# Ordering of the message eviction between the Vector and Scalar engines in the GNN layer of a raw Bass attention + GNN kernel

A Trainium2 kernel in raw Bass, reviewed for correctness before it was run.

## The reference

~~~python
import numpy as np
import jax
import jax.numpy as jnp
def _softmax(x, axis=-1):
    return jax.nn.softmax(x, axis=axis)
def _gelu(x):
    return jax.nn.gelu(x, approximate=True)
def _silu(x):
    return jax.nn.silu(x)
def _sigmoid(x):
    return jax.nn.sigmoid(x)
def _layernorm(x, axis=-1, eps=1e-05):
    m = jnp.mean(x, axis=axis, keepdims=True)
    v = jnp.var(x, axis=axis, keepdims=True)
    return (x - m) / jnp.sqrt(v + eps)
def _scatter_add(tgt, idx, src, axis=0):
    return tgt.at[idx].add(src)
def _segment_sum(src, seg, n):
    return jax.ops.segment_sum(src, seg, n)
kernel_name = 'mk_adj_preln_d2_adj_r2_5ba231'
def setup_inputs(seed: int=0):
    np.random.seed(seed)
    _w = jnp.asarray
    def _rec_inputs():
        import jax
        import jax.numpy as jnp
        _gk = jax.random.key(seed)
        x = -0.0002928 + 1 * jax.random.normal(jax.random.fold_in(_gk, 1), (8, 1024, 256), jnp.float32)
        _a = jax.random.bernoulli(jax.random.fold_in(_gk, 2), 0.00195312, (1024, 1024))
        _a = jnp.logical_or(_a, jnp.swapaxes(_a, -1, -2))
        _a = jnp.logical_or(_a, jnp.eye(1024, dtype=bool))
        adj = _a.astype(jnp.int32)
        return (x, adj)
    x, adj = _rec_inputs()
    def _L0_gnn_setup():
        import jax, jax.numpy as jnp
        import numpy as np
        D_MODEL = 256
        NUM_HEADS = 8
        D_HEAD = D_MODEL // NUM_HEADS
        B, N = (4, 1024)
        key = jax.random.key(seed)
        ks = jax.random.split(key, 10)
        s = 1.0 / np.sqrt(D_MODEL)
        inp = {'h': jax.random.normal(ks[0], (B, N, D_MODEL), dtype=jnp.float32), 'adj': jax.random.randint(ks[1], (N, N), 0, 2, dtype=jnp.int32), 'Wq': jax.random.uniform(ks[2], (D_MODEL, D_MODEL), jnp.float32, -s, s), 'bq': jax.random.uniform(ks[3], (D_MODEL,), jnp.float32, -s, s), 'Wk': jax.random.uniform(ks[4], (D_MODEL, D_MODEL), jnp.float32, -s, s), 'bk': jax.random.uniform(ks[5], (D_MODEL,), jnp.float32, -s, s), 'Wv': jax.random.uniform(ks[6], (D_MODEL, D_MODEL), jnp.float32, -s, s), 'bv': jax.random.uniform(ks[7], (D_MODEL,), jnp.float32, -s, s), 'Wo': jax.random.uniform(ks[8], (D_MODEL, D_MODEL), jnp.float32, -s, s), 'bo': jax.random.uniform(ks[9], (D_MODEL,), jnp.float32, -s, s)}
        return inp
    _L0_gnn_all = _L0_gnn_setup()
    _L0_gnn_in = {k: v for k, v in _L0_gnn_all.items() if k in ('Wq', 'bq', 'Wk', 'bk', 'Wv', 'bv', 'Wo', 'bo')}
    del _L0_gnn_all
    def _L1_gnn_setup():
        import jax, jax.numpy as jnp
        import numpy as np
        B, K, DIN, DOUT = (32, 64, 256, 256)
        key = jax.random.key(seed)
        k1, k2, k3, k4 = jax.random.split(key, 4)
        x = jax.random.normal(k1, (B, K, DIN), dtype=jnp.float32)
        adj = jax.random.randint(k2, (K, K), 0, 2, dtype=jnp.int32)
        W = jax.random.normal(k3, (DOUT, 2 * DIN), dtype=jnp.float32) * 0.02
        b = jax.random.normal(k4, (DOUT,), dtype=jnp.float32) * 0.02
        return {'x': x, 'adj': adj, 'W': W, 'b': b}
    _L1_gnn_all = _L1_gnn_setup()
    _L1_gnn_in = {k: v for k, v in _L1_gnn_all.items() if k in ('W', 'b')}
    del _L1_gnn_all
    return {'x': x, 'adj': adj, 'L0_gnn_Wq': _L0_gnn_in['Wq'], 'L0_gnn_bq': _L0_gnn_in['bq'], 'L0_gnn_Wk': _L0_gnn_in['Wk'], 'L0_gnn_bk': _L0_gnn_in['bk'], 'L0_gnn_Wv': _L0_gnn_in['Wv'], 'L0_gnn_bv': _L0_gnn_in['bv'], 'L0_gnn_Wo': _L0_gnn_in['Wo'], 'L0_gnn_bo': _L0_gnn_in['bo'], 'L1_gnn_W': _L1_gnn_in['W'], 'L1_gnn_b': _L1_gnn_in['b']}
def reference(x, adj, L0_gnn_Wq, L0_gnn_bq, L0_gnn_Wk, L0_gnn_bk, L0_gnn_Wv, L0_gnn_bv, L0_gnn_Wo, L0_gnn_bo, L1_gnn_W, L1_gnn_b):
    import jax
    import jax.numpy as jnp
    def _L0_gnn_ref(h, adj, Wq, bq, Wk, bk, Wv, bv, Wo, bo):
        import jax, jax.numpy as jnp
        import numpy as np
        D_MODEL = 256
        NUM_HEADS = 8
        D_HEAD = D_MODEL // NUM_HEADS
        B, N = (4, 1024)
        b, n, _ = h.shape
        def split_heads(x):
            return x.reshape(b, n, NUM_HEADS, D_HEAD).transpose(0, 2, 1, 3)
        q = split_heads(h @ Wq.T + bq)
        k = split_heads(h @ Wk.T + bk)
        v = split_heads(h @ Wv.T + bv)
        scale = 1.0 / np.sqrt(D_HEAD)
        scores = jnp.einsum('bhqd,bhkd->bhqk', q, k) * scale
        mask = (adj == 0)[None, None, :, :]
        scores = jnp.where(mask, -jnp.inf, scores)
        attn = jax.nn.softmax(scores, axis=-1)
        out = jnp.einsum('bhqk,bhkd->bhqd', attn, v)
        out = out.transpose(0, 2, 1, 3).reshape(b, n, D_MODEL)
        return out @ Wo.T + bo
    def _L1_gnn_ref(x, adj, W, b):
        import jax, jax.numpy as jnp
        import numpy as np
        B, K, DIN, DOUT = (32, 64, 256, 256)
        Din = x.shape[-1]
        Wi, Wj = (W[:, :Din], W[:, Din:])
        mi = jnp.einsum('bkd,od->bko', x, Wi)
        mj = jnp.einsum('bkd,od->bko', x, Wj)
        a = adj.astype(x.dtype)
        deg = a.sum(axis=1)
        out = deg[None, :, None] * (mi + b) + jnp.einsum('ij,bjo->bio', a, mj)
        return out
    h = jnp.maximum(_layernorm(x, axis=-1), 0.0)
    x = x + _L0_gnn_ref(h, adj, L0_gnn_Wq, L0_gnn_bq, L0_gnn_Wk, L0_gnn_bk, L0_gnn_Wv, L0_gnn_bv, L0_gnn_Wo, L0_gnn_bo)
    h = jnp.maximum(_layernorm(x, axis=-1), 0.0)
    x = x + _L1_gnn_ref(h, adj, L1_gnn_W, L1_gnn_b)
    return x
_drawn_inputs = setup_inputs
def setup_inputs(seed=0):
    import zlib
    import numpy as np
    out = dict(_drawn_inputs(seed))
    spreads = {}
    factors = {'L0_gnn_Wq': 5.952,
     'L0_gnn_bq': 8.0,
     'L0_gnn_Wk': 5.825,
     'L0_gnn_bk': 8.0,
     'L0_gnn_bv': 2.727}
    for name, (base, spread) in spreads.items():
        noise = np.random.default_rng([zlib.crc32(name.encode()), seed]).standard_normal(out[name].shape)
        drawn = base * np.exp(spread * noise) if base else spread * noise
        out[name] = jnp.asarray(drawn.astype(out[name].dtype))
    for name, factor in factors.items():
        out[name] = (out[name] * factor).astype(out[name].dtype)
    return out
~~~

## The kernel before

This version failed with a data race:

~~~text
PsumBankConflict: PSUM bank conflict (core 0): Activation READ(side_ps) and the earlier DVE READ(side_ps) both use PSUM bank 7, partitions 0-31, and nothing orders them: the earlier instruction is DVE instruction #263 and engine Activation is only synchronized with DVE instructions through #260. Two engines may not access one 2048-byte PSUM bank within the same 32-partition quadrant at the same time, reads included and whether or not their bytes overlap (here partitions 0-127 on DVE and 0-127 on Activation): the bank is one single-ported RAM per partition and the hardware does not arbitrate. On trn2 the NEFF runs to completion and NRT reports TRAINIUM_NC_ERROR_TYPE_PSUM_COLLISION (NRT_EXEC_COMPLETED_WITH_ERR, code 1004), a colliding read can return corrupted data and a colliding Activation or DVE write is mostly dropped; measured for every pairing of a PE write, an Activation read or write and a DVE read or write in one block, clean across quadrants and across banks. Order the two with a semaphore wait, or put them on different banks. (neuron-cc's scheduler fences such pairs, in a pass concourse does not run; Tile serializes the accesses to each PSUM bank.)
[cut]
~~~

~~~python
from contextlib import ExitStack
import concourse.bass as bass
from concourse import mybir
F32 = mybir.dt.float32
F16 = mybir.dt.float16
BF16 = mybir.dt.bfloat16
I32 = mybir.dt.int32
ALU = mybir.AluOpType
ACT = mybir.ActivationFunctionType
AX_X = mybir.AxisListType.X
B, N, D = 8, 1024, 256
HEADS, DH = 8, 32
P = 128
NT = N // P
KC = D // P
GH = P // DH
QB = 4
UNITS = HEADS * NT
BLOCKS = UNITS // 8
W_SCALE = 64.0
SCALE = float(DH) ** -0.5
EPS = 1e-5
NEG = -1e30
WQ, WK, WV, WO, WI = 0, D, 2 * D, 3 * D, 4 * D
W_COLS = 6 * D
TERMS = [(0, 0), (0, 1), (1, 0)]
def unit(u):
    return u // 32, (u // 8) % QB, (u // 2) % GH, u % 2
def gnn_kernel(nc, x, adj, w_t, b_qk, b_v, b_o, b_msg, ident, out):
    with ExitStack() as ctx:
        def sb(name, shape, dt):
            return ctx.enter_context(nc.sbuf_tensor(name, shape, dt))
        def pb(name, shape, dt):
            return ctx.enter_context(nc.psum_tensor(name, shape, dt))
        ident32 = sb("ident32", [P, P], F32)
        ident16 = sb("ident16", [P, P], F16)
        w16 = sb("w16", [P, 2, KC, W_COLS], F16)
        bias_qk = sb("bias_qk", [P, 2, KC], F32)
        bias_v = sb("bias_v", [P, D], F32)
        bias_o = sb("bias_o", [P, D], F32)
        bias_msg = sb("bias_msg", [P, D], F32)
        minus_half = sb("minus_half", [P, 2], F32)
        mask_add = sb("mask_add", [P, NT, N], BF16)
        adj_t = sb("adj_t", [P, NT, N], F16)
        deg = sb("deg", [P, NT], F32)
        q_op = sb("q_op", [P, HEADS, N], F16)
        k_op = sb("k_op", [P, HEADS, N], F16)
        v_op = sb("v_op", [P, KC, NT, P], F32)
        qk_next = sb("qk_next", [P, 2, 2, KC, N], F16)
        v_next = sb("v_next", [P, NT, D], F32)
        probs = sb("probs", [P, 3, N], F32)
        probs_t = sb("probs_t", [P, GH, NT, 2 * P], F32)
        neg_max = sb("neg_max", [P, UNITS], F32)
        row_sum = sb("row_sum", [P, UNITS], F32)
        inv_sum = sb("inv_sum", [P, 2, GH, DH], F32)
        inv_sum_t = sb("inv_sum_t", [P, 2 * P], F32)
        o32 = sb("o32", [P, 2 * P], F32)
        o16 = sb("o16", [P, 2, KC, N], F16)
        x_in = sb("x_in", [P, 2, 2, D], F32)
        x1 = sb("x1", [P, 2, D], F32)
        stats = sb("stats", [P, 16, 6], F32)
        mean_var = sb("mean_var", [P, 16, 2], F32)
        var_eps = sb("var_eps", [P, 16], F32)
        rstd = sb("rstd", [P, 16], F32)
        neg_mean = sb("neg_mean", [P, 16], F32)
        h32 = sb("h32", [P, 2, D], F32)
        h16 = sb("h16", [P, 2, 2, D], F16)
        h_t = sb("h_t", [P, 2, KC, 2 * P], F16)
        qk32 = sb("qk32", [P, 2, KC, 2 * P], F32)
        msg16 = sb("msg16", [P, NT, 2, D], F16)
        self32 = sb("self32", [P, D], F32)
        base = sb("base", [P, NT, D], F32)
        out32 = sb("out32", [P, 2, 2, D], F32)
        adj_raw = probs_t[:, :, :, :].bitcast(I32).rearrange("p h k q -> p (h k q)").rearrange("p (t n) -> p t n", t=NT)
        adj16 = qk32[:, :, :, :].bitcast(F16).rearrange("p a b n -> p (a b n)").rearrange("p (t n) -> p t n", t=2)
        w_raw = probs[:, :, :].rearrange("p a n -> p (a n)").rearrange("p (c n) -> p c n", c=KC)
        s_ps = pb("s_ps", [P, 2, N], F32)
        t_ps = pb("t_ps", [P, 2, 512], F32)
        o_ps = pb("o_ps", [P, 512], F32)
        side_ps = pb("side_ps", [P, 512], F32)
        sems = {}
        def sem(name):
            sems[name] = ctx.enter_context(nc.semaphore(name))
            return sems[name]
        s_const = sem("s_const")
        s_wload = sem("s_wload")
        s_adjload = [sem(f"s_adjload{t}") for t in range(NT)]
        s_id16 = sem("s_id16")
        s_half = sem("s_half")
        s_whi = sem("s_whi")
        s_wlo = sem("s_wlo")
        s_adj16 = sem("s_adj16")
        s_mask = sem("s_mask")
        s_adjtp = sem("s_adjtp")
        s_adjt = sem("s_adjt")
        s_scores = sem("s_scores")
        s_masked = sem("s_masked")
        s_exp = sem("s_exp")
        s_tp = sem("s_tp")
        s_copy0 = sem("s_copy0")
        s_copy1 = sem("s_copy1")
        s_pv = sem("s_pv")
        s_inv = sem("s_inv")
        s_invtp = sem("s_invtp")
        s_invt = sem("s_invt")
        s_o32 = sem("s_o32")
        s_ohi = sem("s_ohi")
        s_olo = sem("s_olo")
        s_x = [sem("s_x0"), sem("s_x1")]
        s_stats = sem("s_stats")
        s_moments = sem("s_moments")
        s_vareps = sem("s_vareps")
        s_rstd = sem("s_rstd")
        s_negmean = sem("s_negmean")
        s_relu = sem("s_relu")
        s_hhi = sem("s_hhi")
        s_hlo = sem("s_hlo")
        s_side = sem("s_side")
        s_ht = sem("s_ht")
        s_qk32 = sem("s_qk32")
        s_qkhi = sem("s_qkhi")
        s_qklo = sem("s_qklo")
        s_v = sem("s_v")
        s_xbias = sem("s_xbias")
        s_x1done = sem("s_x1done")
        s_msghi = sem("s_msghi")
        s_msglo = sem("s_msglo")
        s_self = sem("s_self")
        s_base = sem("s_base")
        s_sums = sem("s_sums")
        s_out = sem("s_out")
        s_stored = sem("s_stored")
        s_op0 = sem("s_op0")
        s_op1 = sem("s_op1")
        data_sems = dict(sems)
        s_arrive = sem("s_arrive")
        go = {e: sem(f"s_go_{e}") for e in ("pe", "act", "dve", "sp")}
        OP_DMAS = 2 * GH * 4 + 1
        x_t = x.rearrange("b (t p) c -> b p t c", p=P)
        out_t = out.rearrange("b (t p) c -> b p t c", p=P)
        FRONT_TOTALS = {
            "s_x0": 32, "s_x1": 32, "s_stats": 8, "s_moments": 8, "s_vareps": 4, "s_rstd": 4, "s_negmean": 4,
            "s_relu": 4, "s_hhi": 4, "s_hlo": 4, "s_side": 16, "s_ht": 4, "s_qk32": 8,
            "s_qkhi": 8, "s_qklo": 8, "s_v": 4, "s_op0": 16 * OP_DMAS,
        }
        SETUP_TOTALS = FRONT_TOTALS | {
            "s_const": 16 * 5, "s_wload": 16, "s_id16": 2, "s_half": 1, "s_whi": 1, "s_wlo": 1, "s_adj16": NT,
            "s_mask": NT, "s_adjtp": NT, "s_adjt": NT,
        } | {f"s_adjload{t}": 16 for t in range(NT)}
        ROUND_TOTALS = FRONT_TOTALS | {
            "s_scores": UNITS, "s_masked": UNITS, "s_exp": UNITS, "s_tp": 2 * UNITS, "s_copy0": UNITS,
            "s_copy1": UNITS, "s_pv": BLOCKS, "s_inv": BLOCKS, "s_invtp": BLOCKS, "s_invt": BLOCKS,
            "s_o32": BLOCKS, "s_ohi": BLOCKS, "s_olo": BLOCKS,
            "s_x0": 64, "s_x1": 64, "s_stats": 16, "s_moments": 16, "s_vareps": 8, "s_rstd": 8, "s_negmean": 8,
            "s_relu": 8, "s_hhi": 8, "s_hlo": 8, "s_side": 32, "s_ht": 8,
            "s_xbias": 4, "s_x1done": 4, "s_msghi": 8, "s_msglo": 8, "s_self": 8, "s_base": 8,
            "s_sums": 4, "s_out": 4, "s_stored": 64, "s_op1": 16 * OP_DMAS,
        }
        STEPS = UNITS + 13
        def pv_step(k):
            return 8 * k + 10
        def front_pair(s, offset):
            n, o = divmod(s - offset, 8)
            return n if o == 0 and 0 <= n < 4 else None
        def tail_pair(s, offset):
            j, o = divmod(s - offset - pv_step(QB), 8)
            return j if o == 0 and 0 <= j < 4 else None
        def block_at(s, offset):
            k, o = divmod(s - offset - 10, 8)
            return k if o == 0 and 0 <= k < BLOCKS else None
        def leave_round(eng, name):
            eng.sem_inc(s_arrive, 1)
            eng.wait_ge(go[name], 1)
            eng.sem_clear(go[name])
        block = ctx.enter_context(nc.Block())
        @block.sync
        def _(sp):
            def load_front(n, b_next):
                if n >= 2:
                    sp.wait_ge(s_relu, n - 1)
                sp.dma_start(x_in[:, n % 2, :, :], x_pair(b_next, n)).then_inc(s_x[n % 2], 16)
            def x_pair(b, n):
                return x_t[bass.ds(b, 1), :, 2 * n:2 * n + 2, :].rearrange("b p t c -> p (b t) c")
            def load_tail(j, b):
                n = QB + j
                if j < 2:
                    sp.wait_ge(s_relu, n - 1)
                else:
                    sp.wait_ge(s_x1done, j - 1)
                sp.dma_start(x_in[:, n % 2, :, :], x_pair(b, j)).then_inc(s_x[n % 2], 16)
            def move_operands(g, done):
                for h in range(GH):
                    rows = slice(DH * h, DH * h + DH)
                    for r, (q_part, k_part) in enumerate([(0, 0), (0, 1), (1, 0), (1, 1)]):
                        to = slice(DH * r, DH * r + DH)
                        sp.dma_start(q_op[to, GH * g + h, :], qk_next[rows, 0, q_part, g, :]).then_inc(done, 16)
                        sp.dma_start(k_op[to, GH * g + h, :], qk_next[rows, 1, k_part, g, :]).then_inc(done, 16)
                sp.dma_start(v_op[:, g, :, :], v_next[:, :, P * g:P * g + P]).then_inc(done, 16)
            def move_group0():
                sp.wait_ge(s_qkhi, 8)
                sp.wait_ge(s_qklo, 8)
                sp.wait_ge(s_v, 4)
                move_operands(0, s_op0)
            sp.dma_start(w_raw, w_t.rearrange("(c p) n -> p c n", p=P)).then_inc(s_wload, 16)
            sp.dma_start(ident32[:, :], ident).then_inc(s_const, 16)
            sp.dma_start(bias_qk[:, :, :], b_qk).then_inc(s_const, 16)
            for to, of in ((bias_v, b_v), (bias_o, b_o), (bias_msg, b_msg)):
                sp.dma_start(to[:, :], of.to_broadcast([P, D])).then_inc(s_const, 16)
            load_front(0, 0)
            load_front(1, 0)
            for t in range(NT):
                sp.dma_start(adj_raw[:, t, :], adj[P * t:P * t + P, :]).then_inc(s_adjload[t], 16)
            load_front(2, 0)
            load_front(3, 0)
            move_group0()
            leave_round(sp, "sp")
            with sp.Fori(0, B) as b:
                b_next = (b + 1) % B
                move_operands(1, s_op1)
                for n in range(4):
                    load_front(n, b_next)
                load_tail(0, b)
                load_tail(1, b)
                sp.wait_ge(s_scores, UNITS // 2)
                sp.wait_ge(s_pv, QB)
                move_group0()
                load_tail(2, b)
                load_tail(3, b)
                for i in range(NT // 2):
                    sp.wait_ge(s_out, i + 1)
                    sp.dma_start(out_t[bass.ds(b, 1), :, 2 * i:2 * i + 2, :].rearrange("b p t c -> p (b t) c"),
                                 out32[:, i % 2, :, :]).then_inc(s_stored, 16)
                leave_round(sp, "sp")
        @block.tensor
        def _(pe):
            def adj_transposes(t):
                pe.wait_ge(s_adj16, t + 1)
                if t >= 2:
                    pe.wait_ge(s_adjt, t - 1)
                bank = t_ps[:, t % 2, :].bitcast(F16)
                for j in range(NT):
                    mm = pe.transpose(bank[:, P * j:P * j + P], adj16[:, t % 2, P * j:P * j + P], ident16[:, :])
                mm.then_inc(s_adjtp, 1)
            def scores(u):
                g, qb, hh, qt = unit(u)
                if u >= 2:
                    pe.wait_ge(s_masked, u - 1)
                if u == UNITS // 2:
                    pe.wait_ge(s_op1, 16 * OP_DMAS)
                h = GH * g + hh
                at = (2 * qb + qt) * P
                for c in range(2):
                    mm = pe.matmul(s_ps[:, u % 2, 512 * c:512 * c + 512], q_op[:, h, at:at + P],
                                   k_op[:, h, 512 * c:512 * c + 512], start=True, stop=True)
                mm.then_inc(s_scores, 1)
            def transposes(u):
                pe.wait_ge(s_exp, u + 1)
                for half in range(2):
                    if u >= 1:
                        pe.wait_ge((s_copy0, s_copy1)[half], u)
                    for j in range(4):
                        k = 4 * half + j
                        mm = pe.transpose(t_ps[:, half, P * j:P * j + P], probs[:, u % 3, P * k:P * k + P],
                                          ident32[:, :])
                    mm.then_inc(s_tp, 1)
            def times_v(k):
                g = k // QB
                pe.wait_ge(s_copy0, 8 * k + 8)
                pe.wait_ge(s_copy1, 8 * k + 8)
                if k >= 1:
                    pe.wait_ge(s_o32, k)
                for t in range(NT):
                    for hh in range(GH):
                        at = slice(DH * hh, DH * hh + DH)
                        mm = pe.matmul(o_ps[at, 0:2 * P], v_op[:, g, t, at], probs_t[:, hh, t, :],
                                       start=(t == 0), stop=(t == NT - 1))
                mm.then_inc(s_pv, 1)
                pe.wait_ge(s_inv, k + 1)
                for qt in range(2):
                    mm = pe.transpose(o_ps[:, 2 * P + P * qt:2 * P + P * qt + P],
                                      inv_sum[:, qt, :, :].rearrange("p h d -> p (h d)"), ident32[:, :])
                mm.then_inc(s_invtp, 1)
            def turn_h(n):
                pe.wait_ge(s_hhi, n + 1)
                pe.wait_ge(s_hlo, n + 1)
                if n >= 4:
                    pe.wait_ge(s_x1done, n - 3)
                elif n >= 1:
                    pe.wait_ge(s_v, n)
                bank = side_ps[:, :].bitcast(F16).rearrange("p (a c n) -> p a c n", a=2, c=KC)
                for part in range(2):
                    for c in range(KC):
                        for t in range(2):
                            mm = pe.transpose(bank[:, part, c, P * t:P * t + P], h16[:, part, t, P * c:P * c + P],
                                              ident16[:, :])
                mm.then_inc(s_side, 1)
            def q_or_k(n, which):
                if which == 0:
                    pe.wait_ge(s_ht, n + 1)
                else:
                    pe.wait_ge(s_qk32, 2 * n + 1)
                for g in range(KC):
                    col = (WQ, WK)[which] + P * g
                    for i, (w_part, h_part) in enumerate(TERMS):
                        for c in range(KC):
                            mm = pe.matmul(side_ps[:, 2 * P * g:2 * P * g + 2 * P], w16[:, w_part, c, col:col + P],
                                           h_t[:, h_part, c, :], start=(i + c == 0), stop=(i == 2 and c == KC - 1))
                mm.then_inc(s_side, 1)
            def v_pair(n):
                pe.wait_ge(s_qk32, 2 * n + 2)
                for t in range(2):
                    for i, (h_part, w_part) in enumerate(TERMS):
                        for c in range(KC):
                            mm = pe.matmul(side_ps[:, D * t:D * t + D], h_t[:, h_part, c, P * t:P * t + P],
                                           w16[:, w_part, c, WV:WV + D], start=(i + c == 0),
                                           stop=(i == 2 and c == KC - 1))
                mm.then_inc(s_side, 1)
            def messages_read(tiles):
                pe.wait_ge(s_msghi, tiles)
                pe.wait_ge(s_msglo, tiles)
            def output_product(j):
                pe.wait_ge(s_ohi, QB + j + 1)
                pe.wait_ge(s_olo, QB + j + 1)
                if j == 0:
                    pe.wait_ge(s_v, 4)
                else:
                    messages_read(2 * j)
                for t in range(2):
                    at = (2 * j + t) * P
                    for i, (o_part, w_part) in enumerate(TERMS):
                        for c in range(KC):
                            mm = pe.matmul(side_ps[:, D * t:D * t + D], o16[:, o_part, c, at:at + P],
                                           w16[:, w_part, c, WO:WO + D], start=(i + c == 0),
                                           stop=(i == 2 and c == KC - 1))
                mm.then_inc(s_side, 1)
            def messages(j, t):
                if t == 0:
                    pe.wait_ge(s_ht, 4 + j + 1)
                else:
                    messages_read(2 * j + 1)
                for i, (h_part, w_part) in enumerate(TERMS):
                    for c in range(KC):
                        mm = pe.matmul(side_ps[:, :], h_t[:, h_part, c, P * t:P * t + P],
                                       w16[:, w_part, c, WI:WI + 2 * D], start=(i + c == 0),
                                       stop=(i == 2 and c == KC - 1))
                mm.then_inc(s_side, 1)
            def neighbour_sums(j_tiles):
                pe.wait_ge(s_msghi, j_tiles[-1] + 1)
                pe.wait_ge(s_msglo, j_tiles[-1] + 1)
                if j_tiles[0] == 0:
                    pe.wait_ge(s_masked, UNITS)
                for i in range(NT):
                    for j in j_tiles:
                        for part in range(2):
                            mm = pe.matmul(s_ps[:, i // 4, D * (i % 4):D * (i % 4) + D], adj_t[:, j, P * i:P * i + P],
                                           msg16[:, j, part, :], start=(j == 0 and part == 0 and i % 2 == 0),
                                           stop=(j == NT - 1 and part == 1), skip_group_check=True)
                    if j_tiles[-1] == NT - 1 and i % 2 == 1:
                        mm.then_inc(s_sums, 1)
            def front(s):
                if (n := front_pair(s, 4)) is not None:
                    turn_h(n)
                if (n := front_pair(s, 5)) is not None:
                    q_or_k(n, 0)
                if (n := front_pair(s, 6)) is not None:
                    q_or_k(n, 1)
                if (n := front_pair(s, 7)) is not None:
                    v_pair(n)
            pe.wait_ge(s_id16, 2)
            pe.wait_ge(s_whi, 1)
            pe.wait_ge(s_wlo, 1)
            for s in range(32):
                front(s)
            for t in range(NT):
                adj_transposes(t)
            leave_round(pe, "pe")
            with pe.Fori(0, B):
                for s in range(STEPS):
                    if s < UNITS:
                        scores(s)
                    if (k := block_at(s, 0)) is not None:
                        times_v(k)
                    if 0 <= s - 2 < UNITS:
                        transposes(s - 2)
                    front(s)
                    if (j := tail_pair(s, 3)) is not None:
                        output_product(j)
                    if (j := tail_pair(s, 6)) is not None:
                        turn_h(4 + j)
                    if (j := tail_pair(s, 7)) is not None:
                        messages(j, 0)
                    if (j := tail_pair(s, 8)) is not None:
                        messages(j, 1)
                    if s == UNITS + 6:
                        neighbour_sums(range(0, 6))
                neighbour_sums(range(6, 8))
                leave_round(pe, "pe")
        @block.scalar
        def _(act):
            def exponentials(u):
                act.wait_ge(s_masked, u + 1)
                nc.scalar.activation(probs[:, u % 3, :], probs[:, u % 3, :], ACT.Exp, bias=neg_max[:, u:u + 1],
                                     scale=-1.0, accum_out=row_sum[:, u:u + 1]).then_inc(s_exp, 1)
            def copy_half(u):
                _, _, hh, qt = unit(u)
                act.wait_ge(s_tp, 2 * u + 1)
                nc.scalar.copy(probs_t[:, hh, 0:4, P * qt:P * qt + P],
                               t_ps[:, 0, :].rearrange("p (k q) -> p k q", k=4)).then_inc(s_copy0, 1)
            def copy_inverse(k):
                act.wait_ge(s_invtp, k + 1)
                if k >= 1:
                    act.wait_ge(s_o32, k)
                nc.scalar.copy(inv_sum_t[:, :], o_ps[:, 2 * P:4 * P]).then_inc(s_invt, 1)
            def relu(n):
                act.wait_ge(s_negmean, n + 1)
                if n >= 1:
                    act.wait_ge(s_hhi, n)
                    act.wait_ge(s_hlo, n)
                source = x_in[:, n % 2, :, :] if n < 4 else x1[:, :, :]
                for t in range(2):
                    i = 2 * n + t
                    op = nc.scalar.activation(h32[:, t, :], source[:, t, :], ACT.Relu, bias=neg_mean[:, i:i + 1],
                                              scale=rstd[:, i:i + 1])
                op.then_inc(s_relu, 1)
            def copy_h_t(n):
                i = 4 * n if n < 4 else 4 * n + 1
                act.wait_ge(s_side, i + 1)
                nc.scalar.copy(h_t[:, :, :, :].rearrange("p a c n -> p (a c n)"),
                               side_ps[:, :].bitcast(F16)).then_inc(s_ht, 1)
            def evict_qk(n, which):
                act.wait_ge(s_side, 4 * n + 2 + which)
                if n >= 1:
                    act.wait_ge(s_qkhi, 2 * n - 1 + which)
                    act.wait_ge(s_qklo, 2 * n - 1 + which)
                for g in range(KC):
                    op = nc.scalar.activation(qk32[:, which, g, :], side_ps[:, 2 * P * g:2 * P * g + 2 * P],
                                              ACT.Identity, bias=bias_qk[:, which, g:g + 1],
                                              scale=(SCALE if which == 0 else 1.0) / W_SCALE)
                op.then_inc(s_qk32, 1)
            def message_hi(j, t):
                act.wait_ge(s_side, 16 + 4 * j + 3 + t)
                nc.scalar.copy(msg16[:, 2 * j + t, 0, :], side_ps[:, D:2 * D]).then_inc(s_msghi, 1)
            def front(s):
                if (n := front_pair(s, 2)) is not None:
                    relu(n)
                if (n := front_pair(s, 4)) is not None:
                    copy_h_t(n)
                if (n := front_pair(s, 5)) is not None:
                    evict_qk(n, 0)
                if (n := front_pair(s, 6)) is not None:
                    evict_qk(n, 1)
            act.wait_ge(s_wload, 16)
            nc.scalar.activation(w16[:, 0, :, :], w_raw, ACT.Copy, scale=W_SCALE).then_inc(s_whi, 1)
            act.wait_ge(s_id16, 2)
            for s in range(32):
                front(s)
            for t in range(NT):
                act.wait_ge(s_adjload[t], 16)
                if t == 0:
                    act.wait_ge(s_qklo, 8)
                    act.wait_ge(s_qkhi, 8)
                if t >= 2:
                    act.wait_ge(s_adjtp, t - 1)
                nc.scalar.activation(adj16[:, t % 2, :], adj_raw[:, t, :], ACT.Copy,
                                     accum_out=deg[:, t:t + 1]).then_inc(s_adj16, 1)
            leave_round(act, "act")
            with act.Fori(0, B):
                for s in range(STEPS):
                    if 0 <= s - 2 < UNITS:
                        copy_half(s - 2)
                    if (k := block_at(s, 0)) is not None:
                        copy_inverse(k)
                    if s < UNITS:
                        exponentials(s)
                    front(s)
                    if (j := tail_pair(s, 4)) is not None:
                        relu(4 + j)
                    if (j := tail_pair(s, 6)) is not None:
                        copy_h_t(4 + j)
                    if (j := tail_pair(s, 7)) is not None:
                        message_hi(j, 0)
                    if (j := tail_pair(s, 8)) is not None:
                        message_hi(j, 1)
                leave_round(act, "act")
        @block.vector
        def _(dve):
            def mask_scores(u):
                _, qb, _, qt = unit(u)
                dve.wait_ge(s_scores, u + 1)
                if u >= 3:
                    dve.wait_ge(s_tp, 2 * (u - 3) + 2)
                nc.vector.tensor_tensor_reduce(
                    out=probs[:, u % 3, :], in0=s_ps[:, u % 2, :], in1=mask_add[:, 2 * qb + qt, :], scale=-1.0,
                    scalar=3e38, op0=ALU.add, op1=ALU.min, accum_out=neg_max[:, u:u + 1]).then_inc(s_masked, 1)
            def copy_half(u):
                _, _, hh, qt = unit(u)
                dve.wait_ge(s_tp, 2 * u + 2)
                nc.vector.tensor_copy(probs_t[:, hh, 4:8, P * qt:P * qt + P],
                                      t_ps[:, 1, :].rearrange("p (k q) -> p k q", k=4)).then_inc(s_copy1, 1)
            def inverse_sums(k):
                dve.wait_ge(s_exp, 8 * k + 8)
                if k >= 1:
                    dve.wait_ge(s_invtp, k)
                sums = row_sum[:, 8 * k:8 * k + 8].rearrange("p (h q) -> p q h", q=2)
                nc.vector.reciprocal(inv_sum[:, :, :, :],
                                     sums[:, :, :, None].to_broadcast([P, 2, GH, DH])).then_inc(s_inv, 1)
            def normalise(k):
                g, qb = divmod(k, QB)
                dve.wait_ge(s_invt, k + 1)
                if k >= 1:
                    dve.wait_ge(s_olo, k)
                nc.vector.tensor_tensor(o32[:, :], o_ps[:, 0:2 * P], inv_sum_t[:, :], ALU.mult).then_inc(s_o32, 1)
                dve.wait_ge(s_o32, k + 1)
                nc.vector.tensor_copy(o16[:, 0, g, 2 * P * qb:2 * P * qb + 2 * P], o32[:, :]).then_inc(s_ohi, 1)
            def statistics(n):
                if n < 4:
                    dve.wait_ge(s_x[n % 2], 16 * (n // 2 + 1))
                source = x_in[:, n % 2, :, :] if n < 4 else x1[:, :, :]
                for t in range(2):
                    i = 2 * n + t
                    nc.vector.bn_stats(stats[:, i, :], source[:, t, :]).then_inc(s_stats, 1)
                for t in range(2):
                    i = 2 * n + t
                    dve.wait_ge(s_stats, i + 1)
                    nc.vector.bn_aggr(mean_var[:, i, :], stats[:, i, :]).then_inc(s_moments, 1)
            def negative_mean(n):
                dve.wait_ge(s_rstd, n + 1)
                nc.vector.scalar_tensor_tensor(
                    out=neg_mean[:, 2 * n:2 * n + 2], in0=mean_var[:, 2 * n:2 * n + 2, 0], scalar=-1.0,
                    in1=rstd[:, 2 * n:2 * n + 2], op0=ALU.mult, op1=ALU.mult).then_inc(s_negmean, 1)
            def h_hi(n):
                dve.wait_ge(s_relu, n + 1)
                if n >= 1:
                    dve.wait_ge(s_side, (4 * n - 3) if n < 5 else 4 * n - 2)
                nc.vector.tensor_copy(h16[:, 0, :, :], h32[:, :, :]).then_inc(s_hhi, 1)
            def qk_hi(n, which):
                dve.wait_ge(s_qk32, 2 * n + which + 1)
                nc.vector.tensor_copy(qk_next[:, which, 0, :, 2 * P * n:2 * P * n + 2 * P],
                                      qk32[:, which, :, :]).then_inc(s_qkhi, 1)
            def evict_v(n):
                dve.wait_ge(s_side, 4 * n + 4)
                nc.vector.scalar_tensor_tensor(
                    out=v_next[:, 2 * n:2 * n + 2, :], in0=side_ps[:, :].rearrange("p (t c) -> p t c", t=2),
                    scalar=1.0 / W_SCALE, in1=bias_v[:, None, :].to_broadcast([P, 2, D]), op0=ALU.mult,
                    op1=ALU.add).then_inc(s_v, 1)
            def first_residual(j):
                dve.wait_ge(s_side, 16 + 4 * j + 1)
                dve.wait_ge(s_xbias, j + 1)
                if j >= 1:
                    dve.wait_ge(s_relu, 4 + j)
                    dve.wait_ge(s_base, 2 * j)
                nc.vector.scalar_tensor_tensor(
                    out=x1[:, :, :], in0=side_ps[:, :].rearrange("p (t c) -> p t c", t=2), scalar=1.0 / W_SCALE,
                    in1=x_in[:, j % 2, :, :], op0=ALU.mult, op1=ALU.add).then_inc(s_x1done, 1)
                dve.wait_ge(s_x1done, j + 1)
            def message_rest(j, t):
                i = 2 * j + t
                dve.wait_ge(s_side, 16 + 4 * j + 3 + t)
                if i >= 1:
                    dve.wait_ge(s_base, i)
                nc.vector.scalar_tensor_tensor(out=self32[:, :], in0=side_ps[:, 0:D], scalar=1.0 / W_SCALE,
                                               in1=bias_msg[:, :], op0=ALU.mult, op1=ALU.add).then_inc(s_self, 1)
                dve.wait_ge(s_msghi, i + 1)
                nc.vector.scalar_tensor_tensor(out=msg16[:, i, 1, :], in0=side_ps[:, D:2 * D], scalar=1.0,
                                               in1=msg16[:, i, 0, :], op0=ALU.mult,
                                               op1=ALU.subtract).then_inc(s_msglo, 1)
                dve.wait_ge(s_self, i + 1)
                nc.vector.scalar_tensor_tensor(out=base[:, i, :], in0=self32[:, :], scalar=deg[:, i:i + 1],
                                               in1=x1[:, t, :], op0=ALU.mult, op1=ALU.add).then_inc(s_base, 1)
            def result(i):
                dve.wait_ge(s_sums, i + 1)
                if i == 0:
                    dve.wait_ge(s_base, NT)
                if i >= 2:
                    dve.wait_ge(s_stored, 16 * (i - 1))
                bank = s_ps[:, i // 2, 512 * (i % 2):512 * (i % 2) + 512].rearrange("p (t c) -> p t c", t=2)
                nc.vector.scalar_tensor_tensor(out=out32[:, i % 2, :, :], in0=bank, scalar=1.0 / W_SCALE,
                                               in1=base[:, 2 * i:2 * i + 2, :], op0=ALU.mult,
                                               op1=ALU.add).then_inc(s_out, 1)
            def front(s):
                if (n := front_pair(s, 0)) is not None:
                    statistics(n)
                if (n := front_pair(s, 1)) is not None:
                    negative_mean(n)
                if (n := front_pair(s, 2)) is not None:
                    h_hi(n)
                if (n := front_pair(s, 5)) is not None:
                    qk_hi(n, 0)
                if (n := front_pair(s, 6)) is not None:
                    qk_hi(n, 1)
                if (n := front_pair(s, 7)) is not None:
                    evict_v(n)
            dve.wait_ge(s_const, 16 * 5)
            nc.vector.tensor_copy(ident16[:, :], ident32[:, :]).then_inc(s_id16, 1)
            nc.vector.tensor_scalar(bias_qk[:, 0, :], bias_qk[:, 0, :], SCALE, None, ALU.mult).then_inc(s_id16, 1)
            dve.wait_ge(s_whi, 1)
            nc.vector.scalar_tensor_tensor(out=w16[:, 1, :, :], in0=w_raw, scalar=W_SCALE, in1=w16[:, 0, :, :],
                                           op0=ALU.mult, op1=ALU.subtract).then_inc(s_wlo, 1)
            for s in range(32):
                front(s)
            for t in range(NT):
                dve.wait_ge(s_adjload[t], 16)
                nc.vector.tensor_scalar(mask_add[:, t, :], adj_raw[:, t, :], 0.0, NEG, ALU.is_equal,
                                        ALU.mult).then_inc(s_mask, 1)
                dve.wait_ge(s_adjtp, t + 1)
                nc.vector.tensor_copy(adj_t[:, :, P * t:P * t + P],
                                      t_ps[:, t % 2, :].bitcast(F16).rearrange("p (j q) -> p j q", j=NT)
                                      ).then_inc(s_adjt, 1)
            leave_round(dve, "dve")
            with dve.Fori(0, B):
                for s in range(STEPS):
                    if s < UNITS:
                        mask_scores(s)
                    if (k := block_at(s, -1)) is not None:
                        inverse_sums(k)
                    if 0 <= s - 2 < UNITS:
                        copy_half(s - 2)
                    if s == 4:
                        dve.wait_ge(s_op1, 16 * OP_DMAS)
                    front(s)
                    if (k := block_at(s, 1)) is not None:
                        normalise(k)
                    if (j := tail_pair(s, 3)) is not None:
                        first_residual(j)
                        statistics(4 + j)
                    if (j := tail_pair(s, 4)) is not None:
                        negative_mean(4 + j)
                    if (j := tail_pair(s, 5)) is not None:
                        h_hi(4 + j)
                    if (j := tail_pair(s, 7)) is not None:
                        message_rest(j, 0)
                    if (j := tail_pair(s, 8)) is not None:
                        message_rest(j, 1)
                for i in range(NT // 2):
                    result(i)
                leave_round(dve, "dve")
        @block.gpsimd
        def _(pool):
            def inverse_deviation(n):
                at = slice(2 * n, 2 * n + 2)
                pool.wait_ge(s_moments, 2 * n + 2)
                nc.gpsimd.tensor_scalar(var_eps[:, at], mean_var[:, at, 1], 1.0, EPS, ALU.mult,
                                        ALU.add).then_inc(s_vareps, 1)
                pool.wait_ge(s_vareps, n + 1)
                nc.gpsimd.tensor_tensor(rstd[:, at], var_eps[:, at], minus_half[:, :], ALU.pow).then_inc(s_rstd, 1)
            def h_lo(n):
                pool.wait_ge(s_hhi, n + 1)
                nc.gpsimd.tensor_tensor(h16[:, 1, :, :], h32[:, :, :], h16[:, 0, :, :],
                                        ALU.subtract).then_inc(s_hlo, 1)
            def qk_lo(n, which):
                at = slice(2 * P * n, 2 * P * n + 2 * P)
                pool.wait_ge(s_qkhi, 2 * n + which + 1)
                nc.gpsimd.tensor_tensor(qk_next[:, which, 1, :, at], qk32[:, which, :, :],
                                        qk_next[:, which, 0, :, at], ALU.subtract).then_inc(s_qklo, 1)
            def o_lo(k):
                g, qb = divmod(k, QB)
                at = slice(2 * P * qb, 2 * P * qb + 2 * P)
                pool.wait_ge(s_ohi, k + 1)
                nc.gpsimd.tensor_tensor(o16[:, 1, g, at], o32[:, :], o16[:, 0, g, at],
                                        ALU.subtract).then_inc(s_olo, 1)
            def x_bias(j):
                n = 4 + j
                pool.wait_ge(s_x[n % 2], 16 * (n // 2 + 1))
                for t in range(2):
                    op = nc.gpsimd.tensor_tensor(x_in[:, n % 2, t, :], x_in[:, n % 2, t, :], bias_o[:, :], ALU.add)
                op.then_inc(s_xbias, 1)
            def front(s):
                if (n := front_pair(s, 0)) is not None:
                    inverse_deviation(n)
                if (n := front_pair(s, 2)) is not None:
                    h_lo(n)
                if (n := front_pair(s, 5)) is not None:
                    qk_lo(n, 0)
                if (n := front_pair(s, 6)) is not None:
                    qk_lo(n, 1)
            def end_round(totals):
                pool.wait_ge(s_arrive, 4)
                for name, value in totals.items():
                    pool.wait_ge(data_sems[name], value)
                for name in totals:
                    pool.sem_clear(data_sems[name])
                pool.sem_clear(s_arrive)
                for s in go.values():
                    pool.sem_inc(s, 1)
            nc.gpsimd.memset(minus_half[:, :], -0.5).then_inc(s_half, 1)
            pool.wait_ge(s_half, 1)
            for s in range(32):
                front(s)
            end_round(SETUP_TOTALS)
            with pool.Fori(0, B):
                for s in range(STEPS):
                    front(s)
                    if (k := block_at(s, 1)) is not None:
                        o_lo(k)
                    if (j := tail_pair(s, 2)) is not None:
                        x_bias(j)
                    if (j := tail_pair(s, 3)) is not None:
                        inverse_deviation(4 + j)
                    if (j := tail_pair(s, 5)) is not None:
                        h_lo(4 + j)
                end_round(ROUND_TOTALS)
def kernel(x, adj, L0_gnn_Wq, L0_gnn_bq, L0_gnn_Wk, L0_gnn_bk, L0_gnn_Wv, L0_gnn_bv, L0_gnn_Wo, L0_gnn_bo,
           L1_gnn_W, L1_gnn_b):
    import numpy as np
    import concourse.bacc as bacc
    from concourse.bass_utils import run_bass_kernel_spmd
    W = np.asarray(L1_gnn_W)
    w_t = np.concatenate([np.asarray(w).T for w in (L0_gnn_Wq, L0_gnn_Wk, L0_gnn_Wv, L0_gnn_Wo, W[:, :D], W[:, D:])],
                         axis=1)
    b_qk = np.stack([np.asarray(L0_gnn_bq).reshape(KC, P), np.asarray(L0_gnn_bk).reshape(KC, P)]).transpose(2, 0, 1)
    arrays = {
        "in_x": x, "in_adj": adj, "in_w_t": w_t, "in_b_qk": b_qk,
        "in_b_v": np.asarray(L0_gnn_bv)[None], "in_b_o": np.asarray(L0_gnn_bo)[None],
        "in_b_msg": np.asarray(L1_gnn_b)[None], "in_ident": np.eye(P, dtype=np.float32),
    }
    arrays = {n: np.ascontiguousarray(a) for n, a in arrays.items()}
    nc = bacc.Bacc("TRN2", target_bir_lowering=False, num_devices=1)
    args = [nc.dram_tensor(n, a.shape, mybir.dt.from_np(a.dtype), kind="ExternalInput").ap()
            for n, a in arrays.items()]
    result = nc.dram_tensor("out", (B, N, D), F32, kind="ExternalOutput").ap()
    gnn_kernel(nc, *args, result)
    r = run_bass_kernel_spmd(nc, [arrays], core_ids=[0])
    return r.results[0]["out"]
~~~

## The change

The kernel runs a pre-norm graph-attention layer and a message-passing layer over eight batches, overlapping the next batch's projections with the current batch's attention. This revision makes the Vector engine's part of the message eviction begin only once the Scalar engine has copied the high fp16 half out of `side_ps`. The two engines then read the shared PSUM bank one after the other. The later wait on the same semaphore becomes redundant and is removed.

~~~diff
--- before.py
+++ after.py
@@ -554,14 +554,13 @@
                     in1=x_in[:, j % 2, :, :], op0=ALU.mult, op1=ALU.add).then_inc(s_x1done, 1)
                 dve.wait_ge(s_x1done, j + 1)
             def message_rest(j, t):
                 i = 2 * j + t
-                dve.wait_ge(s_side, 16 + 4 * j + 3 + t)
+                dve.wait_ge(s_msghi, i + 1)
                 if i >= 1:
                     dve.wait_ge(s_base, i)
                 nc.vector.scalar_tensor_tensor(out=self32[:, :], in0=side_ps[:, 0:D], scalar=1.0 / W_SCALE,
                                                in1=bias_msg[:, :], op0=ALU.mult, op1=ALU.add).then_inc(s_self, 1)
-                dve.wait_ge(s_msghi, i + 1)
                 nc.vector.scalar_tensor_tensor(out=msg16[:, i, 1, :], in0=side_ps[:, D:2 * D], scalar=1.0,
                                                in1=msg16[:, i, 0, :], op0=ALU.mult,
                                                op1=ALU.subtract).then_inc(s_msglo, 1)
                 dve.wait_ge(s_self, i + 1)
~~~

## The check

The check is the build for the chip, then a run in the instruction-level simulator with its race detector on. The run must end, and the outputs must be finite and agree with the reference within bounds. The ways it can end:

A. it passes
B. a data race: two accesses to the same memory (SBUF, PSUM or DRAM) that nothing orders, a PSUM bank conflict among them
C. a semaphore race: a wait that different increments can meet, or an increment or clear that is not ordered with a wait and can change what the wait sees
D. deadlock or hang: instructions wait on each other for ever, whether the build finds the cycle, the simulator stops, or the run times out
E. NaN or inf turns up in an output or on the way
F. wrong values: finite, but they differ from the reference by more than the check allows
G. a read of memory that was never written or still holds another tile's data, or an access out of bounds
H. the build refuses the kernel: no space, an operand or instruction that the hardware rules do not allow, or a check of the builder such as low-precision accumulation
I. the chip stops the program with an error

## The review, before the run

**The reported conflict.** `message_hi` (Scalar) and the `self32` read in `message_rest` (Vector) both started on the same `s_side` value and read bank 7. The PSUM page of the Trainium skill counts read against read in one bank and quadrant as a collision. Vector now issues `dve.wait_ge(s_msghi, i + 1)` before either of its reads. Scalar increments `s_msghi` when its read is done, after waiting on `s_side`, so Vector is also behind PE. The pair is closed.

**The rest of `side_ps`.**
- `messages(j, 1)` waits through `messages_read(2j+1)`. `s_msglo` comes after the `self32` read in Vector order, so both readers are finished.
- `output_product(j)` waits for 2j tiles, or for `s_v` 4 when j is 0.
- `turn_h(4+j)` waits for `s_x1done` j+1, and `turn_h(n)` in the front waits for `s_v` n.
- The q, k and v products wait for `s_ht` and `s_qk32`. No Scalar/Vector pair is left unordered.

**Deadlock.** At step 49 Scalar needs `mask_scores(49)`, which precedes `message_rest(0,0)` on Vector. `messages(0,0)` needs `s_ht` 5 from step 48. Steps 50, 58 and 66, where `times_v` falls together with a message, need `inverse_sums` from steps 49, 57 and 65. No cycle appears.

**Other PSUM banks.**
- `s_ps`: `scores(u)` waits for `s_masked` u-1. The neighbour sums wait for all 64 masks.
- The even row tile's `start` clears the whole bank, so the odd tile's first matmul overwrites. The second call then accumulates.
- `result(i)` reads a bank that PE has finished.
- `t_ps` halves have one reader each. In `o_ps`, Scalar precedes Vector by `s_invt`, and PE waits for `s_o32`.

**SBUF reuse.**
- `probs_t` is safe because `times_v(k)` precedes `transposes(8k+8)` in PE order.
- `qk_next` is guarded by the `s_op1` wait at step 4.
- `x_in`, `x1`, `h32`, `h16` and `self32` each have a matching wait.
- Each `s_x` slot has one load in flight, since the next load depends on a consumer of the last.

**Counts per round.** `s_side` 32, `s_tp` 128, `s_x0` and `s_x1` 64, `s_msghi`, `s_msglo`, `s_self` and `s_base` 8, and `s_op0` and `s_op1` 16·33 all match `ROUND_TOTALS`. Clears follow four arrivals and the full counts. The `go` semaphores are ordered through `s_arrive`.

**Least trusted place: `s_stored`.** Stores alternate between two `out32` slots, but all four increment this one semaphore by 16. `result(2)` refills slot 0 after `dve.wait_ge(s_stored, 16 * (i - 1))`, that is 16.

- SP issues store 0 after `s_out` 1 and store 1 after `s_out` 2. Nothing makes store 1 wait for store 0.
- Both are therefore in flight when Vector waits, with up to 32 increments possible against a threshold of 16. Store 1 alone, or part of each, can meet it.
- `result(3)` waiting for 32 has the same trouble with stores 1 and 2.
- The DMA page of the Trainium skill says completion is not FIFO per issuing engine, and asks for one semaphore per in-flight slot.
- A store takes about 2 µs and a `result` under 1 µs, so the overlap is real.

Every other DMA semaphore is waited at its full total or has one transfer in flight (`s_adjload{t}`, `s_x0`, `s_x1`, `s_wload`). The previous run stopped at the first message tile, so this code had never been reached. If the detector treats stores of one queue as finishing in order, the kernel passes. If it reports the memory access instead of the wait, the failure is a race on `out32`.

**Numerics.** The fp16 high/low splits, the weight scale of 64, the mask and the degree term agree with the reference. The diagonal of `adj` leaves no empty softmax row.

Chances: A 0.30, B 0.11, C 0.48, D 0.02, E 0.01, F 0.05, G 0.01, H 0.01, I 0.01.

Forecast: C

## The result

The version failed with a semaphore race.

~~~text
SemaphoreRace: DVE (I-3418) waits for semaphore $155 s_stored >= 16, which can be met by SP (I-238) (incremented it to 16) and also by SP (I-240) (incremented it to 32): on hardware the wait may pass after either.
~~~

## The repair

A later version passed the same check. Against the failing version:

~~~diff
--- before.py
+++ after.py
@@ -129,7 +129,7 @@
         s_base = sem("s_base")
         s_sums = sem("s_sums")
         s_out = sem("s_out")
-        s_stored = sem("s_stored")
+        s_stored = [sem("s_stored0"), sem("s_stored1")]
         s_op0 = sem("s_op0")
         s_op1 = sem("s_op1")
         data_sems = dict(sems)
@@ -154,7 +154,7 @@
             "s_x0": 64, "s_x1": 64, "s_stats": 16, "s_moments": 16, "s_vareps": 8, "s_rstd": 8, "s_negmean": 8,
             "s_relu": 8, "s_hhi": 8, "s_hlo": 8, "s_side": 32, "s_ht": 8,
             "s_xbias": 4, "s_x1done": 4, "s_msghi": 8, "s_msglo": 8, "s_self": 8, "s_base": 8,
-            "s_sums": 4, "s_out": 4, "s_stored": 64, "s_op1": 16 * OP_DMAS,
+            "s_sums": 4, "s_out": 4, "s_stored0": 32, "s_stored1": 32, "s_op1": 16 * OP_DMAS,
         }
         STEPS = UNITS + 13
         def pv_step(k):
@@ -229,7 +229,7 @@
                 for i in range(NT // 2):
                     sp.wait_ge(s_out, i + 1)
                     sp.dma_start(out_t[bass.ds(b, 1), :, 2 * i:2 * i + 2, :].rearrange("b p t c -> p (b t) c"),
-                                 out32[:, i % 2, :, :]).then_inc(s_stored, 16)
+                                 out32[:, i % 2, :, :]).then_inc(s_stored[i % 2], 16)
                 leave_round(sp, "sp")
         @block.tensor
         def _(pe):
@@ -571,7 +571,7 @@
                 if i == 0:
                     dve.wait_ge(s_base, NT)
                 if i >= 2:
-                    dve.wait_ge(s_stored, 16 * (i - 1))
+                    dve.wait_ge(s_stored[i % 2], 16 * (i // 2))
                 bank = s_ps[:, i // 2, 512 * (i % 2):512 * (i % 2) + 512].rearrange("p (t c) -> p t c", t=2)
                 nc.vector.scalar_tensor_tensor(out=out32[:, i % 2, :, :], in0=bank, scalar=1.0 / W_SCALE,
                                                in1=base[:, 2 * i:2 * i + 2, :], op0=ALU.mult,
~~~

## Why

The fault is in lines the change did not touch. The store loop on SP issues

`out32[:, i % 2, :, :]).then_inc(s_stored, 16)`

four times per trip of the batch loop. In `result(i)` the Vector engine waits, for i of 2 and 3, with

`dve.wait_ge(s_stored, 16 * (i - 1))`

before it refills the same slot of `out32`. The intended meaning for i = 2 is that store 0 has finished, so slot 0 is free.

The semaphore does not say that. Before its first store SP waits for `s_out` 1, and before its second for `s_out` 2. `result(0)` and `result(1)` provide those values without waiting on any store. SP has no wait on `s_stored` between the two stores, so nothing makes store 1 wait for store 0. Both are allowed to be in flight when Vector reaches the wait, and up to 32 increments can arrive against a threshold of 16.

The tool message follows directly. `s_stored` is cleared in `end_round`, so within a round the first store brings it to 16 and the second to 32. The only wait for 16 on `s_stored` in the Vector code is that of `result(2)`. The two SP instructions in the message are therefore store 0 ("incremented it to 16") and store 1 ("incremented it to 32"). Which trip of the batch loop was running is not shown.

`result(3)` waits for 32 and has the same ambiguity between store 1 and store 2. The tool stopped at the earlier wait, so this second case was not reported.

The changed lines in `message_rest` have nothing to do with this failure. They precede every `result` in the Vector code of a trip. The run reached a wait in `result(2)`, so it had passed the place where the earlier bank conflict stopped it. The store fault stood in the earlier version too, behind that conflict.

The repair gives each slot its own semaphore, and its four hunks belong together.
- `s_stored = [sem("s_stored0"), sem("s_stored1")]` creates the pair.
- `then_inc(s_stored[i % 2], 16)` makes stores 0 and 2 count on the first, and stores 1 and 3 on the second.
- `dve.wait_ge(s_stored[i % 2], 16 * (i // 2))` makes `result(2)` wait for 16 on the first and `result(3)` for 16 on the second.
- The totals become 32 and 32, which `end_round` needs in order to wait for and clear both by name.

This is a cure and does not merely silence the check. Store 2 is issued only after `s_out` 3, which `result(2)` increments after its own wait on the first semaphore. Store 0 is therefore the only store that can bring that semaphore to 16 while the wait is pending. The same holds for store 1 and `result(3)`. Each semaphore has one store in flight at a time, and the two slots can still drain together. The later version with only this difference passed the check.

The evidence does not show whether any byte of `out32` was actually overwritten early in the failing run. Making SP wait for each store before issuing the next would also remove the ambiguity, at the cost of overlap (not run).

## On a chip

Yes, it can do harm: the wait may pass while part of store 0 is still unread, and `result(2)` then overwrites slot 0, so wrong rows would go to DRAM with no error. This rests on the DMA page of the Trainium skill, which says that a transfer's engines finish independently and that a wait can pass early when two transfers in flight share a semaphore, with stale reads measured on trn2 in another program. No run of this kernel on a chip is shown.

## The review in hindsight

The review forecast the right letter and named the semaphore, the wait and the two stores. The deciding step was "Nothing makes store 1 wait for store 0." It looked for the order between the two incrementing transfers and did not rest on the total of 64 in `ROUND_TOTALS`. It then compared the threshold of 16 with the 32 increments that could arrive.

It also separated this semaphore from the others by asking which ones have a single transfer in flight or are waited at their full total. Seeing that the previous run stopped before `result` kept the old failure from hiding this one.

One phrase is too strong. "Store 1 alone, or part of each, can meet it" treats both routes as equal. Increments are strongly ordered on each engine. If both equal-shaped stores run on the same 16 engines, store 1's increment on an engine lands after store 0's there. The realistic route is then part of each: eight engines finished with both stores and eight with neither already gives 16. The conclusion stands.

## What to carry to other kernels

When several DMAs increment one semaphore, list which of them can be in flight when each wait is reached; if nothing makes one of them wait for another, a threshold below the count reached once all of them have finished does not name any one transfer. Give each buffer slot its own semaphore, and check that the next transfer on it is issued only after the wait on the previous one. A correct total at the end of a round does not vouch for the partial waits inside it. When a fix clears the first reported fault, read the code after that point as if it had never been run.
